# A change to a kernel

A Trainium2 kernel in Tile for eight cores. Each change is traced through the code before it is run; then its result is given, and at the end why.

## The reference

~~~python
import numpy as np
import jax
import jax.numpy as jnp
def _softmax(x, axis=-1):
    return jax.nn.softmax(x, axis=axis)
def _gelu(x):
    return jax.nn.gelu(x, approximate=True)
def _silu(x):
    return jax.nn.silu(x)
def _sigmoid(x):
    return jax.nn.sigmoid(x)
def _layernorm(x, axis=-1, eps=1e-5):
    m = jnp.mean(x, axis=axis, keepdims=True)
    v = jnp.var(x, axis=axis, keepdims=True)
    return (x - m) / jnp.sqrt(v + eps)
def _scatter_add(tgt, idx, src, axis=0):
    return tgt.at[idx].add(src)
def _segment_sum(src, seg, n):
    return jax.ops.segment_sum(src, seg, n)
kernel_name = 'mk_conv_preact_d1_conv_nchw768_fd60a1'
def setup_float32(seed: int = 0):
    np.random.seed(seed)
    _w = jnp.asarray
    def _rec_inputs():
        import jax
        import jax.numpy as jnp
        _gk = jax.random.key(0)
        x = -0.0001538 + 1 * jax.random.normal(jax.random.fold_in(_gk, 1), (8, 768, 32, 32), jnp.float32)
        return x
    x = _rec_inputs()
    def _L0_conv_setup():
        import jax, jax.numpy as jnp
        import numpy as np
        N_HEADS = 12
        D_EMBED = 768
        D_HEAD = D_EMBED // N_HEADS
        key = jax.random.key(0)
        k1, k2, k3, k4, k5 = jax.random.split(key, 5)
        b, c, h, w = (8, D_EMBED, 32, 32)
        scale = 1.0 / np.sqrt(D_EMBED)
        return {'x': jax.random.normal(k1, (b, c, h, w), dtype=jnp.float32), 'in_proj_w': jax.random.normal(k2, (3 * D_EMBED, D_EMBED), dtype=jnp.float32) * scale, 'in_proj_b': jax.random.normal(k3, (3 * D_EMBED,), dtype=jnp.float32) * 0.02, 'out_proj_w': jax.random.normal(k4, (D_EMBED, D_EMBED), dtype=jnp.float32) * scale, 'out_proj_b': jax.random.normal(k5, (D_EMBED,), dtype=jnp.float32) * 0.02}
    _L0_conv_all = _L0_conv_setup()
    _L0_conv_in = {k: v for k, v in _L0_conv_all.items() if k in ('in_proj_w', 'in_proj_b', 'out_proj_w', 'out_proj_b', )}
    del _L0_conv_all
    return {
        "x": x,
        "L0_conv_in_proj_w": _L0_conv_in["in_proj_w"],
        "L0_conv_in_proj_b": _L0_conv_in["in_proj_b"],
        "L0_conv_out_proj_w": _L0_conv_in["out_proj_w"],
        "L0_conv_out_proj_b": _L0_conv_in["out_proj_b"],
    }
def reference_float32(x, L0_conv_in_proj_w, L0_conv_in_proj_b, L0_conv_out_proj_w, L0_conv_out_proj_b):
    import jax
    import jax.numpy as jnp
    def _L0_conv_ref(x, in_proj_w, in_proj_b, out_proj_w, out_proj_b):
        import jax, jax.numpy as jnp
        import numpy as np
        N_HEADS = 12
        D_EMBED = 768
        D_HEAD = D_EMBED // N_HEADS
        b, c, h, w = x.shape
        s = h * w
        xs = x.reshape(b, c, s).transpose(0, 2, 1)
        qkv = xs @ in_proj_w.T + in_proj_b
        q, k, v = jnp.split(qkv, 3, axis=-1)
        q = q.reshape(b, s, N_HEADS, D_HEAD).transpose(0, 2, 1, 3)
        k = k.reshape(b, s, N_HEADS, D_HEAD).transpose(0, 2, 1, 3)
        v = v.reshape(b, s, N_HEADS, D_HEAD).transpose(0, 2, 1, 3)
        scores = jnp.einsum('bhqd,bhkd->bhqk', q, k) / jnp.sqrt(jnp.float32(D_HEAD))
        attn = jax.nn.softmax(scores, axis=-1)
        out = jnp.einsum('bhqk,bhkd->bhqd', attn, v)
        out = out.transpose(0, 2, 1, 3).reshape(b, s, c)
        out = out @ out_proj_w.T + out_proj_b
        return out.transpose(0, 2, 1).reshape(b, c, h, w)
    def _gn(v, G=32, eps=1e-5):
        B_, C_, H_, W_ = v.shape
        g = v.reshape(B_, G, C_ // G, H_, W_)
        m = jnp.mean(g, axis=(2, 3, 4), keepdims=True)
        s = jnp.var(g, axis=(2, 3, 4), keepdims=True)
        return ((g - m) / jnp.sqrt(s + eps)).reshape(v.shape)
    def _ln_c(v, eps=1e-6):
        m = jnp.mean(v, axis=1, keepdims=True)
        s = jnp.var(v, axis=1, keepdims=True)
        return (v - m) / jnp.sqrt(s + eps)
    def _ln_t(v, eps=1e-5):
        m = jnp.mean(v, axis=-1, keepdims=True)
        s = jnp.var(v, axis=-1, keepdims=True)
        return (v - m) / jnp.sqrt(s + eps)
    def _to_tokens(v):
        B_, C_, H_, W_ = v.shape
        return v.reshape(B_, C_, H_ * W_).transpose(0, 2, 1)
    def _from_tokens(t, like):
        B_, C_, H_, W_ = like.shape
        return t.transpose(0, 2, 1).reshape(B_, C_, H_, W_)
    x = x + _L0_conv_ref(_gn(x), L0_conv_in_proj_w, L0_conv_in_proj_b, L0_conv_out_proj_w, L0_conv_out_proj_b)
    return x
_drawn_inputs = setup_float32
def setup_float32(seed=0):
    import zlib
    import numpy as np
    out = dict(_drawn_inputs(seed))
    spreads = {}
    factors = {'L0_conv_in_proj_b': 2.841, 'L0_conv_out_proj_b': 2.783}
    for name, (base, spread) in spreads.items():
        noise = np.random.default_rng([zlib.crc32(name.encode()), seed]).standard_normal(out[name].shape)
        drawn = base * np.exp(spread * noise) if base else spread * noise
        out[name] = jnp.asarray(drawn.astype(out[name].dtype))
    for name, factor in factors.items():
        out[name] = (out[name] * factor).astype(out[name].dtype)
    return out
def setup_inputs():
    return {k: jnp.asarray(v).astype(jnp.bfloat16) for k, v in setup_float32(0).items()}
def reference(**inputs):
    out = reference_float32(**{k: v.astype(jnp.float32) for k, v in inputs.items()})
    return jax.tree.map(lambda v: v.astype(jnp.bfloat16), out)
~~~

## The kernel

This version passes the check below.

~~~python
from collections import deque
import concourse.bass as bass
from concourse import mybir
from concourse.libnrt import (
    PhysicalAddress,
    get_dma_mask_from_physical,
    logical_to_physical_core_id,
)
from concourse.masks import make_identity
F32 = mybir.dt.float32
BF16 = mybir.dt.bfloat16
AF = mybir.ActivationFunctionType
ALU = mybir.AluOpType
ET = mybir.EngineType
AX = mybir.AxisListType
NB, C, S = 8, 768, 1024
NCT = 6
NH, HD = 12, 64
NHP = 6
NKT = 8
QC = 256
NQC = S // QC
NU = 4
RING = 6
EPS = 1e-5
SAFE = 2.0**60
SQ_J = (2, 4, 5)
DVE_J = (0, 1, 3)
SUM_J = ((2, 512, 1024), (4, 0, 1024), (5, 0, 1024))
NWARM = (16, 8)
ORDER = """w5 w4 a0 q41 o2 o0 q00 a1 w3 q40 b1 w2 w1 k4 b0 o1 v01 q11 q31 k5 k3 q50 q30 v11 v31 v30 k0 k1 v21 q10 q51 k2 q20 q21 v00 v20 v10 q01"""
def input_shard_spec():
    return {}
def kernel(tc, ins, outs):
    nc = tc.nc
    x_d = ins["x"]
    w_in = ins["L0_conv_in_proj_w"]
    b_in = ins["L0_conv_in_proj_b"]
    w_out = ins["L0_conv_out_proj_w"]
    b_out = ins["L0_conv_out_proj_b"]
    out = outs[0]
    const = tc.sbuf_pool(name="const", bufs=1)
    with (
        const as const,
        tc.sbuf_pool(name="pring", bufs=RING) as pring,
        tc.sbuf_pool(name="work", bufs=2) as work,
        tc.tile_pool(name="recvd", bufs=1, space=bass.MemoryType.DRAM) as dpool,
        tc.psum_pool(name="psum", bufs=4) as psum,
    ):
        xt = const.tile([128, NCT, S], BF16, name="xt")
        xn = const.tile([128, NCT, S], BF16, name="xn")
        wt = const.tile([128, NCT, 3 * C], BF16, name="wt")
        wot = const.tile([128, NHP, NCT, 128], BF16, name="wot")
        kt = const.tile([128, NHP, S], BF16, name="kt")
        raw = const.tile([128, 18, C], BF16, name="raw")
        raw_o = const.tile([128, NCT, C], BF16, name="raw_o")
        qt = const.tile([128, NHP, S], BF16, name="qt")
        va = const.tile([128, NKT, NH, HD + 1], BF16, name="va")
        ident = const.tile([128, 128], BF16, name="ident")
        gmat = const.tile([128, 128], F32, name="gmat")
        bias_b = const.tile([18, 128], BF16, name="bias_b")
        bo_b = const.tile([128, NCT], BF16, name="bo_b")
        bias = const.tile([128, 18], F32, name="bias")
        bo = const.tile([128, NCT], F32, name="bo")
        stats = const.tile([128, 2 * len(DVE_J), 6], F32, name="stats")
        mv = const.tile([128, 2], F32, name="mv")
        pst = const.tile([128, 5, 2], F32, name="pst")
        gst = const.tile([128, 2], F32, name="gst")
        gsb = const.tile([128, 2], F32, name="gsb")
        rstd = const.tile([128, 1], F32, name="rstd")
        mhalf = const.tile([128, 1], F32, name="mhalf")
        nc.vector.memset(mhalf[:], -0.5)
        nc.vector.memset(pst[:, 4, 1:2], EPS * NCT / len(DVE_J))
        nbias = const.tile([128, 1], F32, name="nbias")
        rall = const.tile([128, NQC * NHP, 4], F32, name="rall")
        pid = nc.sync.partition_id()
        x_v = x_d.rearrange("b (p j) h w -> b p j (h w)", j=NCT)
        def load_w(t, n, eng):
            eng.dma_start(out=raw[:, t : t + n, :],
                          in_=w_in[t * 128 : (t + n) * 128, :].rearrange("(t p) c -> p t c", p=128))
        def load_x(j, n, eng, reg):
            eng.dma_start(out=xt[:, j : j + n, :],
                          in_=x_v[bass.ds(reg, 1), :, j : j + n, :].rearrange("b p j s -> (b p) j s"))
        load_w(6, 1, nc.scalar)
        load_w(0, 1, nc.scalar)
        for j in range(NCT):
            load_x(j, 1, nc.sync, pid)
        nc.gpsimd.dma_start(out=bias_b[:], in_=b_in.rearrange("(t p) -> t p", p=128))
        nc.gpsimd.dma_start(out=bo_b[:], in_=b_out.rearrange("(p j) -> p j", j=NCT))
        for w in ORDER.split():
            n = int(w[1])
            if w[0] == "w":
                load_w(6 + n, 1, nc.sync)
                load_w(n, 1, nc.sync)
            elif w[0] == "a":
                load_w(12 + 3 * n, 2, nc.sync)
            elif w[0] == "b":
                load_w(14 + 3 * n, 1, nc.sync)
        nc.sync.dma_start(out=raw_o[:], in_=w_out.rearrange("(p j) c -> p j c", j=NCT))
        make_identity(nc, ident[:])
        nc.gpsimd.memset(gmat[:], 0.25 * len(DVE_J) / NCT)
        gv = gmat[:].rearrange("p (a b) -> p a b", b=4)
        nc.gpsimd.affine_select(out=gv, in_=gv, pattern=[[-4, 32], [0, 4]], compare_op=ALU.is_ge,
                                fill=0.0, base=0, channel_multiplier=1)
        nc.gpsimd.affine_select(out=gv, in_=gv, pattern=[[4, 32], [0, 4]], compare_op=ALU.is_ge,
                                fill=0.0, base=3, channel_multiplier=-1)
        nc.gpsimd.memset(va[:, :, :, HD : HD + 1], 1.0)
        nc.gpsimd.tensor_copy(bo[:], bo_b[:])
        rows = (slice(0, 64), slice(64, 128))
        sync = mybir.DependencyInfo(mybir.DependencyClass.Sync, mybir.DependencyReason.DATA)
        def mm2(ks, a, lhsT, rhs, first, last):
            yield from passes(((0, ks), (1, ks)), a, lhsT, rhs, lambda p, k: p == 0 and first(k),
                              lambda p, k: p == 1 and last(k))
        def passes(seq, a, lhsT, rhs, first, last):
            fin = []
            was = None
            for p, ks in seq:
                if was not in (None, p):
                    yield
                    n = nc.tensor.nop()
                    for m in fin:
                        tc.add_manual_dep(n.ins, m.ins.name, sync, reason="row tiles swap banks")
                was = p
                for k in ks:
                    fin = []
                    for r in range(2):
                        b = r ^ p
                        fin.append(nc.tensor.matmul(a(k, b), lhsT=lhsT(k, r, b), rhs=rhs(k, r, b),
                                                    start=first(p, k), stop=last(p, k)))
        def mm6(a, n, lhsT, rhs):
            yield from mm2(range(NCT), lambda k, b: a[:, b, 0:n], lhsT, rhs, lambda k: k == 0, lambda k: k == NCT - 1)
        def acc_tile():
            return psum.tile([128, 2, 512], F32, name="acc", tag="ps")
        def acc_tile_b():
            return psum.tile([128, 2, 1024], BF16, name="accb", tag="ps")
        def wtrans(ts, cp=None):
            a = acc_tile_b()
            n = len(ts)
            for k, t in enumerate(ts):
                rv = raw[:, t, :].rearrange("p (c j) -> p j c", j=NCT)
                for j in range(NCT):
                    for r in range(2):
                        col = (k * NCT + j) * 64
                        nc.tensor.transpose(a[:, r, col : col + 64], rv[rows[r], j, :], ident[rows[r], rows[r]])
            for k, t in enumerate(ts):
                (cp or nc.vector.tensor_copy)(
                    wt[:, :, t * 128 : (t + 1) * 128].rearrange("p j (r o) -> p r j o", r=2),
                    a[:, :, k * 384 : (k + 1) * 384].rearrange("p r (j o) -> p r j o", j=NCT))
        def wotrans(js):
            a = acc_tile_b()
            for k, j in enumerate(js):
                for hp in range(NHP):
                    for r in range(2):
                        col = (k * NHP + hp) * 64
                        nc.tensor.transpose(
                            a[:, r, col : col + 64], raw_o[rows[r], j, hp * 128 : (hp + 1) * 128], ident[rows[r], rows[r]]
                        )
            for k, j in enumerate(js):
                nc.vector.tensor_copy(
                    wot[:, :, j, :].rearrange("p h (r o) -> p r h o", r=2),
                    a[:, :, k * 384 : (k + 1) * 384].rearrange("p r (h o) -> p r h o", h=NHP))
        def proj_k(hp):
            a = acc_tile()
            yield from mm6(a, 512,
                lambda j, r, b: wt[rows[r], j, C + hp * 128 : C + (hp + 1) * 128],
                lambda j, r, b: xn[rows[r], j, b * 512 : (b + 1) * 512])
            nc.vector.tensor_scalar(kt[:, hp, :], a[:].rearrange("p b s -> p (b s)"), bias[:, 6 + hp : 7 + hp], None, ALU.add)
        def proj_q(hp, half):
            a = acc_tile()
            s0 = half * 512
            yield from mm6(a, QC,
                lambda j, r, b: wt[rows[r], j, hp * 128 : (hp + 1) * 128],
                lambda j, r, b: xn[rows[r], j, s0 + b * QC : s0 + (b + 1) * QC])
            nc.vector.tensor_scalar(qt[:, hp, s0 : s0 + 512].rearrange("p (b s) -> p b s", b=2), a[:, :, 0:QC],
                                    bias[:, hp : hp + 1], None, ALU.add)
        def proj_v(st, half):
            a = acc_tile()
            o0 = 2 * C + half * 384
            yield from mm6(a, 384,
                lambda j, r, b: xn[rows[r], j, (st + b) * 128 : (st + b + 1) * 128],
                lambda j, r, b: wt[rows[r], j, o0 : o0 + 384])
            nc.vector.tensor_copy(va[:, st : st + 2, half * 6 : half * 6 + 6, 0:HD],
                                  a[:, :, 0:384].rearrange("p b (h d) -> p b h d", d=HD))
        ptiles = {}
        def score_unit(step, u):
            c, hp = step
            if u == 0:
                ptiles[step] = pring.tile([128, NU, 2, 2 * QC], BF16, name="pt", tag="pt")
            s = psum.tile([128, 2, 512], F32, name="sc", tag="ps")
            for k in range(2):
                for h in range(2):
                    nc.tensor.matmul(
                        s[:, h, k * QC : (k + 1) * QC],
                        lhsT=kt[rows[h], hp, (2 * u + k) * 128 : (2 * u + k + 1) * 128],
                        rhs=qt[rows[h], hp, c * QC : (c + 1) * QC], start=True, stop=True)
            nc.scalar.activation(ptiles[step][:, u, :, :], s[:, :, :], AF.Exp, scale=0.125)
        o_t = {}
        def av(step):
            c, hp = step
            if c not in o_t:
                o_t[c] = work.tile([128, 2, C], BF16, name="o_t", tag="o_t", bufs=NQC)
            p = ptiles.pop(step)
            a = acc_tile()
            early = NKT - 2 if step == (NQC - 1, NHP - 1) else NKT
            k1 = [(h, k) for h in range(2) for k in range(early)]
            k2 = [(h, k) for h in range(2) for k in range(early, NKT)]
            seq = ((0, k1), (1, k1 + k2), (0, k2)) if k2 else ((0, k1), (1, k1))
            yield from passes(seq,
                lambda i, b: a[:, b, i[0] * 65 : (i[0] + 1) * 65],
                lambda i, r, b: p[rows[r], i[1] // 2, i[0], (i[1] % 2) * QC + b * 128 : (i[1] % 2) * QC + (b + 1) * 128],
                lambda i, r, b: va[rows[r], i[1], 2 * hp + i[0], :],
                lambda q, i: q == 0 and i == (0, 0), lambda q, i: q == seq[-1][0] and i == seq[-1][1][-1])
            av4 = a[:, :, 0:130].rearrange("p q (h d) -> p q h d", d=65)
            rr = rall[:, c * NHP + hp, :].rearrange("p (q h) -> p q h", q=2)
            nc.vector.reciprocal(rr, av4[:, :, :, 64])
            nc.vector.tensor_tensor(
                o_t[c][:, :, hp * 128 : (hp + 1) * 128].rearrange("p q (h d) -> p q h d", d=HD),
                av4[:, :, :, 0:64], rr.unsqueeze(3).to_broadcast([128, 2, 2, 64]), ALU.mult)
        ot_t = {}
        def otrans(c, hps):
            if c not in ot_t:
                ot_t[c] = work.tile([128, NHP, QC], BF16, name="ot_t", tag="ot_t")
            a = acc_tile_b()
            for k, hp in enumerate(hps):
                for q in range(2):
                    for r in range(2):
                        col = (k * 2 + q) * 64
                        nc.tensor.transpose(
                            a[:, r, col : col + 64], o_t[c][rows[r], q, hp * 128 : (hp + 1) * 128], ident[rows[r], rows[r]])
            for k, hp in enumerate(hps):
                for r in range(2):
                    nc.vector.tensor_scalar(
                        ot_t[c][:, hp, :].rearrange("p (q r s) -> p r q s", q=2, r=2)[:, r],
                        a[:, r, k * 128 : (k + 1) * 128].rearrange("p (q s) -> p q s", q=2),
                        bias[:, 12 + hp : 13 + hp], None, ALU.add)
        y_t = {}
        def outproj(c, jp):
            if jp == 0:
                y_t[c] = work.tile([128, NCT, QC], BF16, name="y_t", tag="y_t")
            a = acc_tile()
            yield from mm6(a, QC,
                lambda hp, r, b: wot[rows[r], hp, 2 * jp + b, :],
                lambda hp, r, b: ot_t[c][rows[r], hp, :])
            emit_y(c, jp, a)
        def outproj_early(c, hold):
            y_t[c] = work.tile([128, NCT, QC], BF16, name="y_t", tag="y_t")
            hold[:] = [acc_tile()]
            yield from outproj_part(c, hold[0], ((0, range(NHP - 1)), (1, range(NHP - 1))))
        def outproj_late(c, hold):
            yield from outproj_part(c, hold[0], ((1, (NHP - 1,)), (0, (NHP - 1,))))
            emit_y(c, 0, hold[0])
        def outproj_part(c, a, seq):
            yield from passes(seq, lambda hp, b: a[:, b, 0:QC],
                lambda hp, r, b: wot[rows[r], hp, b, :],
                lambda hp, r, b: ot_t[c][rows[r], hp, :],
                lambda p, hp: p == 0 and hp == 0, lambda p, hp: p == 0 and hp == NHP - 1)
        def emit_y(c, jp, a):
            for b in range(2):
                j = 2 * jp + b
                nc.vector.scalar_tensor_tensor(
                    y_t[c][:, j, :], a[:, b, 0:QC], bo[:, j : j + 1],
                    xt[:, j, c * QC : (c + 1) * QC], ALU.add, ALU.add)
        out_v = out.rearrange("b (p j) h w -> b p j (h w)", j=NCT)
        recv_d = dpool.tile([128, 7, NCT * QC], BF16, name="recv_d")
        raw_r = raw[:, 0:14, :].rearrange("p (r a) c -> p r (a c)", r=7)
        wt_r = wt[:].rearrange("p j o -> p (j o)")[:, 0 : 7 * NCT * QC].rearrange("p (r a) -> p r a", r=7)
        recvs = [recv_d[:], raw_r, raw_r, wt_r]
        flag = const.tile([128, 1], F32, name="flag")
        flag2 = const.tile([128, 2], F32, name="flag2")
        flags = const.tile([128, 8], F32, name="flags")
        flag_i = const.tile([1, 1], mybir.dt.int32, name="flag_i")
        ones = const.tile([128, 1], F32, name="ones")
        nc.gpsimd.memset(flags[:], 0.0)
        nc.gpsimd.memset(ones[:], 1.0)
        coll = []
        def open_collective(c):
            last = c == NQC - 1
            cm = tc.collective(replica_groups=[list(range(8))], shared_outs=[recvs[c]] + [flags[:]] * last,
                               sems=NCT + 1 if last else 1, alternate_barrier_sems=True)
            coll[:] = [cm, cm.__enter__()]
        def close_collective():
            coll[0].__exit__(None, None, None)
        def to_root(sem, src, dst, store):
            cc = coll[1]
            for arm in tc.SwitchCoreId([ET.Pool, ET.SP], n=256):
                rank = arm.logical % 8
                root_l = arm.logical - rank
                def phys(lg):
                    return logical_to_physical_core_id(lg, arm.node_id_4, trn_type="TRN2")
                if rank:
                    pa = PhysicalAddress.from_phys(phys(root_l), node_id=arm.node_id_4)
                    mask = get_dma_mask_from_physical(arm.pa.phys, pa.phys)
                    cc.remote_dma(dst[:, rank - 1, :], src, remote_sem=sem,
                                  pid=pa.pnc, routing_id=pa.rid, dma_engine_mask=mask)
                else:
                    n = sum(
                        bin(get_dma_mask_from_physical(phys(root_l + r), arm.pa.phys)).count("1")
                        for r in range(1, 8)
                    )
                    cc.wait_entry_barrier(synchronizes=[dst])
                    cc.wait_inc(sem, n, acquire=[dst])
                    store()
        def gather(c, si, j0, nj):
            y = y_t[c]
            dst = recvs[c][:, :, j0 * QC : (j0 + nj) * QC]
            def store():
                ov = out_v[:, :, j0 : j0 + nj, c * QC : (c + 1) * QC]
                nc.sync.dma_start(out=ov[0], in_=y[:, j0 : j0 + nj, :])
                for j in range(nj):
                    nc.sync.dma_start(out=ov[1:8, :, j, :].rearrange("r p s -> p r s"),
                                      in_=dst[:, :, j * QC : (j + 1) * QC])
            to_root(coll[1].sems[si], y[:, j0 : j0 + nj, :].rearrange("p j s -> p (j s)"), dst, store)
        def gather_flags():
            r = rall[:].rearrange("p a b -> p (a b)")
            nc.vector.tensor_reduce(flag2[:, 0:1], r, AX.X, ALU.max)
            nc.vector.tensor_reduce(flag2[:, 1:2], r, AX.X, ALU.min)
            nc.vector.tensor_scalar(flag2[:, 0:1], flag2[:, 0:1], SAFE, None, ALU.is_gt)
            nc.vector.tensor_scalar(flag2[:, 1:2], flag2[:, 1:2], 1.0 / SAFE, None, ALU.is_lt)
            nc.vector.tensor_tensor(flag[:], flag2[:, 0:1], flag2[:, 1:2], ALU.add)
            to_root(coll[1].sems[NCT], flag[:], flags[:].unsqueeze(2)[:, 0:7, :],
                    lambda: nc.sync.dma_start(out=flags[:, 7:8], in_=flag[:]))
        def exact():
            nc.sync.dma_start(out=raw[:], in_=w_in.rearrange("(t p) c -> p t c", p=128))
            for t in range(18):
                a = psum.tile([128, NCT, 128], BF16, name="xa", tag="ps")
                rv = raw[:, t, :].rearrange("p (c j) -> p j c", j=NCT)
                for j in range(NCT):
                    nc.tensor.transpose(a[:, j, :], rv[:, j, :], ident[:])
                nc.vector.tensor_copy(wt[:, :, t * 128 : (t + 1) * 128], a[:])
            with tc.For_i(0, NB, 1) as b:
                nc.sync.dma_start(out=xt[:], in_=x_v[bass.ds(b, 1)].rearrange("b p j s -> (b p) j s"))
                st = work.tile([128, 2 * NCT, 6], F32, name="xst", tag="xst", bufs=1)
                sc = work.tile([128, 8], F32, name="xsc", tag="xsc", bufs=1)
                for i in range(2 * NCT):
                    nc.vector.bn_stats(st[:, i, :], xt[:, i // 2, (i % 2) * 512 : (i % 2) * 512 + 512])
                nc.vector.bn_aggr(sc[:, 0:2], st[:].rearrange("p a b -> p (a b)"))
                nc.vector.scalar_tensor_tensor(sc[:, 1:2], sc[:, 0:1], sc[:, 0:1], sc[:, 1:2], ALU.mult, ALU.add)
                g = psum.tile([128, 2], F32, name="xg", tag="ps")
                nc.tensor.matmul(g[:], lhsT=gmat[:], rhs=sc[:, 0:2], start=True, stop=True)
                nc.vector.tensor_scalar(sc[:, 2:4], g[:], NCT / len(DVE_J), None, ALU.mult)
                nc.vector.scalar_tensor_tensor(sc[:, 4:5], sc[:, 2:3], sc[:, 2:3], sc[:, 3:4], ALU.mult, ALU.subtract)
                nc.vector.tensor_scalar(sc[:, 5:6], sc[:, 4:5], -1.0, EPS, ALU.mult, ALU.add)
                nc.gpsimd.tensor_tensor(sc[:, 6:7], sc[:, 5:6], mhalf[:], ALU.pow)
                for j in range(NCT):
                    nc.vector.tensor_scalar(xn[:, j, :], xt[:, j, :], sc[:, 2:3], sc[:, 6:7], ALU.subtract, ALU.mult)
                for hp in range(NHP):
                    for dst, o0, bi in ((qt, 0, 0), (kt, C, 6)):
                        a = acc_tile()
                        for h in range(2):
                            for j in range(NCT):
                                nc.tensor.matmul(a[:, h, :], lhsT=wt[:, j, o0 + hp * 128 : o0 + (hp + 1) * 128],
                                                 rhs=xn[:, j, h * 512 : (h + 1) * 512], start=j == 0, stop=j == NCT - 1)
                        nc.vector.tensor_scalar(dst[:, hp, :], a[:].rearrange("p b s -> p (b s)"),
                                                bias[:, bi + hp : bi + hp + 1], None, ALU.add)
                for t in range(NKT):
                    a = acc_tile()
                    for h in range(2):
                        for j in range(NCT):
                            nc.tensor.matmul(a[:, h, 0:384], lhsT=xn[:, j, t * 128 : (t + 1) * 128],
                                             rhs=wt[:, j, 2 * C + h * 384 : 2 * C + (h + 1) * 384],
                                             start=j == 0, stop=j == NCT - 1)
                    nc.vector.tensor_copy(va[:, t, :, 0:HD].rearrange("p (a h) d -> p a h d", a=2),
                                          a[:, :, 0:384].rearrange("p a (h d) -> p a h d", d=HD))
                for c in range(NQC):
                    o = work.tile([128, 2, C], BF16, name="xo", tag="o_t", bufs=NQC)
                    for q in range(2):
                        for hd in range(NH):
                            hp, rw = hd // 2, rows[hd % 2]
                            s = acc_tile()
                            s0 = c * QC + q * 128
                            for h in range(2):
                                nc.tensor.matmul(s[:, h, :], lhsT=qt[rw, hp, s0 : s0 + 128],
                                                 rhs=kt[rw, hp, h * 512 : (h + 1) * 512], start=True, stop=True)
                            m = work.tile([128, 4], F32, name="xm", tag="xm")
                            nc.vector.tensor_reduce(m[:, 0:1], s[:].rearrange("p a b -> p (a b)"), AX.X, ALU.max)
                            nc.vector.tensor_scalar(m[:, 1:2], m[:, 0:1], -0.125, None, ALU.mult)
                            p = pring.tile([128, 2, S], BF16, name="xp", tag="pt")
                            nc.scalar.activation(p[:, 0, :], s[:].rearrange("p a b -> p (a b)"), AF.Exp,
                                                 scale=0.125, bias=m[:, 1:2], accum_out=m[:, 2:3])
                            nc.vector.reciprocal(m[:, 3:4], m[:, 2:3])
                            a = psum.tile([128, NKT, 128], BF16, name="xpt", tag="ps")
                            for k in range(NKT):
                                nc.tensor.transpose(a[:, k, :], p[:, 0, k * 128 : (k + 1) * 128], ident[:])
                            nc.vector.tensor_copy(p[:, 1, :], a[:].rearrange("p k q -> p (k q)"))
                            u = psum.tile([128, HD], F32, name="xu", tag="ps")
                            for k in range(NKT):
                                nc.tensor.matmul(u[:], lhsT=p[:, 1, k * 128 : (k + 1) * 128], rhs=va[:, k, hd, 0:HD],
                                                 start=k == 0, stop=k == NKT - 1)
                            nc.vector.tensor_scalar(o[:, q, hd * HD : (hd + 1) * HD], u[:], m[:, 3:4], None, ALU.mult)
                    ot = work.tile([128, NHP, QC], BF16, name="xot", tag="ot_t")
                    for hp in range(NHP):
                        a = psum.tile([128, QC], BF16, name="xoa", tag="ps")
                        for q in range(2):
                            nc.tensor.transpose(a[:, q * 128 : (q + 1) * 128], o[:, q, hp * 128 : (hp + 1) * 128], ident[:])
                        nc.vector.tensor_scalar(ot[:, hp, :], a[:], bias[:, 12 + hp : 13 + hp], None, ALU.add)
                    y = work.tile([128, NCT, QC], BF16, name="xy", tag="y_t")
                    for j in range(NCT):
                        a = psum.tile([128, QC], F32, name="xya", tag="ps")
                        for hp in range(NHP):
                            nc.tensor.matmul(a[:], lhsT=wot[:, hp, j, :], rhs=ot[:, hp, :],
                                             start=hp == 0, stop=hp == NHP - 1)
                        nc.vector.scalar_tensor_tensor(y[:, j, :], a[:], bo[:, j : j + 1],
                                                       xt[:, j, c * QC : (c + 1) * QC], ALU.add, ALU.add)
                    nc.sync.dma_start(out=out_v[bass.ds(b, 1), :, :, c * QC : (c + 1) * QC].rearrange("b p j s -> (b p) j s"),
                                      in_=y[:])
        def plan():
            P = 0.263
            static = []
            ready = {("w", 0): 0.0}
            def add(key, deps, cost, dve, fn, *a):
                static.append((key, deps, cost, dve, lambda: fn(*a)))
            def add_k(hp):
                add(("k", hp), [("w", hp)], 12 * P, 1.2, proj_k, hp)
            def add_q(hp, c):
                add(("q", hp, c), [("w", hp)], 6 * P, 0.65, proj_q, hp, c)
            def add_v(st, half):
                add(("v", st, half), [("wv", half)], 9 * P, 0.9, proj_v, st, half)
            def add_w(hp):
                add(("w", hp), [("raw", f"w{hp}")], 0.55, 1.0, wtrans, (6 + hp, hp))
            at = -4.4
            for w in ORDER.split():
                if w[0] in "wab":
                    at += 0.6 * {"w": 2, "a": 2, "b": 1}[w[0]]
                    ready["raw", w] = at
            ready["raw", "o"] = at + 3.6
            for w in ORDER.split():
                n = [int(d) for d in w if d.isdigit()]
                if w[0] == "k":
                    add_k(*n)
                elif w[0] == "q":
                    add_q(*n)
                elif w[0] == "v":
                    add_v(2 * n[0], n[1])
                elif w[0] == "w":
                    add_w(*n)
                elif w[0] == "a":
                    add(("wv0", n[0]), [("raw", w)], 0.55, 1.0, wtrans, (12 + 3 * n[0], 13 + 3 * n[0]))
                elif w[0] == "b":
                    add(("wv", n[0]), [("wv0", n[0]), ("raw", w)], 0.3, 0.5, wtrans, (14 + 3 * n[0],))
                else:
                    add(("wo", n[0]), [("raw", "o")], 0.55, 1.0, wotrans, (2 * n[0], 2 * n[0] + 1))
            steps = [(c, hp) for c in range(NQC) for hp in range(NHP)]
            units = deque()
            cand = []
            avq = []
            post = deque()
            t = 0.0
            dve_free = 0.0
            act = [0.0]
            ps = [0.0] * 4
            nps = 0
            AHEAD = 1
            av_done = 0
            extra = 0
            av_left = {c: set(range(NHP)) for c in range(NQC)}
            issued_steps = 0
            ACT = 0.92
            LAT = 0.25
            def unit_at(s, u):
                c, hp = s
                if u == 0 and issued_steps - av_done >= RING:
                    return None
                r = [ready.get(("q", hp, c // 2)), ready.get(("k", hp))]
                return None if None in r else max(r + [ps[nps % 4], act[0] - AHEAD])
            def deps_at(deps, slot=True):
                r = [ready.get(d) for d in deps]
                return None if None in r else max(r + [ps[nps % 4]] * slot)
            def issue_unit():
                nonlocal t, issued_steps, nps
                s, u = units.popleft()
                if u == 0:
                    issued_steps += 1
                score_unit(s, u)
                t += 2 * P / 2
                act[0] = max(act[0], t + LAT) + ACT
                ps[nps % 4] = act[0] + LAT
                nps += 1
                if u == NU - 1:
                    avq.append((act[0] + LAT, s))
            def next_unit():
                nonlocal extra
                if not units:
                    for s in steps:
                        if s[0] and ("k", NHP - 1) not in ready and extra >= 7:
                            break
                        if s[0] == NQC - 1 and steps[0][0] < s[0]:
                            break
                        r = unit_at(s, 0)
                        if r is not None and r <= max(t, ps[nps % 4], act[0] - AHEAD):
                            units.extend((s, u) for u in range(NU))
                            steps.remove(s)
                            extra += s[0] > 0
                            break
                        if r is not None:
                            cand.append(r)
                return unit_at(*units[0]) if units else None
            def start(item):
                nonlocal t, nps
                key, cost, dve, fn = item
                g = fn()
                if key == "late":
                    slot = hold_slot.pop()
                else:
                    slot = nps % 4
                    ps[slot] = 1e9
                    nps += 1
                if g is None:
                    t += cost
                    done(item, slot)
                    return None
                next(g)
                t += cost / 2
                return item, slot, g
            def done(item, slot):
                nonlocal dve_free
                dve_free = max(dve_free, t + LAT) + item[2]
                ps[slot] = dve_free + LAT
                key = item[0]
                if isinstance(key, tuple):
                    ready[key] = dve_free + LAT
                if isinstance(key, tuple) and key[0] == "av":
                    c, hp = key[1:]
                    av_left[c].remove(hp)
                    if c == NQC - 1:
                        post_last(hp)
                    elif not av_left[c] & set(range(hp // 3 * 3, hp // 3 * 3 + 3)):
                        post_half(c, hp // 3, not av_left[c])
            def finish(run):
                nonlocal t
                item, slot, g = run
                for _ in g:
                    pass
                t += item[1] / 2
                if item[0] == "early":
                    hold_slot.append(slot)
                else:
                    done(item, slot)
            hold = []
            hold_slot = []
            def post_half(c, half, last):
                post.append(([("av", c, 3 * half + i) for i in range(3)], ("ot", c, half), 0.3, 0.6,
                             lambda: otrans(c, range(3 * half, 3 * half + 3))))
                if last:
                    for jp in range(3):
                        def f(jp=jp):
                            yield from outproj(c, jp)
                            if jp == 2:
                                gather(c, 0, 0, NCT)
                                close_collective()
                                open_collective(c + 1)
                        post.append(([("ot", c, 0), ("ot", c, 1), ("wo", 0), ("wo", 1), ("wo", 2)],
                                     None, 6 * P, 0.7, f))
            def post_last(hp):
                c = NQC - 1
                for part, hps in enumerate(((0, 1, 2), (3, 4), (5,))):
                    if hp in hps and not av_left[c] & set(hps):
                        post.append(([("av", c, h) for h in hps], ("ot", c, part), 0.1 * len(hps), 0.2 * len(hps),
                                     lambda hps=hps: otrans(c, hps)))
                if hp == NHP - 2:
                    post.append(([("ot", c, 0), ("ot", c, 1), ("wo", 0), ("wo", 1), ("wo", 2)],
                                 "early", 5 * P, 0, lambda: outproj_early(c, hold)))
                if hp == NHP - 1:
                    for jp in range(3):
                        def f(jp=jp):
                            yield from outproj(c, jp) if jp else outproj_late(c, hold)
                            for i in range(2):
                                gather(c, 2 * jp + i, 2 * jp + i, 1)
                            if jp == 0:
                                gather_flags()
                        post.append(([("ot", c, 2)], None if jp else "late", 6 * P if jp else P, 0.7, f))
            def choose(r):
                nonlocal av_done
                if post and post[0][1] == "early" and (steps or len(units) > 1 or static):
                    r0 = None
                else:
                    r0 = post and deps_at(post[0][0], post[0][1] != "late")
                hungry = r is None and act[0] - t < 2.0 and issued_steps - av_done < RING
                if post and r0 is not None:
                    if r0 <= t:
                        return post.popleft()[1:]
                    cand.append(r0)
                for kind in ("static", "av") if hungry else ("av", "static"):
                    if kind == "static":
                        for i, it in enumerate(static[:10]):
                            r = deps_at(it[1])
                            if r is not None and r <= t:
                                del static[i]
                                return (it[0],) + it[2:]
                            if r is not None:
                                cand.append(r)
                        continue
                    for i, (at, s) in enumerate(avq):
                        r = deps_at([("v", st, s[1] // 3) for st in range(0, NKT, 2)])
                        if r is not None:
                            r = max(r, at - 0.9 * (s == (NQC - 1, NHP - 1)))
                            if r <= t:
                                del avq[i]
                                av_done += 1
                                return ("av",) + s, 1.07, 0.45, lambda: av(s)
                            cand.append(r)
                return None
            def unit_now():
                r = next_unit()
                if r is not None and r <= t:
                    issue_unit()
                    return True, r
                if r is not None:
                    cand.append(r)
                return False, r
            open_runs = deque()
            while steps or units or avq or post or static or open_runs:
                cand.clear()
                did, r = unit_now()
                if did:
                    while unit_now()[0]:
                        pass
                    if open_runs:
                        finish(open_runs.popleft())
                    continue
                item = choose(r) if len(open_runs) < 2 else None
                if item is not None:
                    prev = open_runs.popleft() if open_runs else None
                    run = start(item)
                    if run is not None:
                        open_runs.append(run)
                    if prev is not None:
                        finish(prev)
                    continue
                if open_runs:
                    t += 0.15
                    finish(open_runs.popleft())
                    continue
                t = max(t + 0.01, min(cand))
            print("planned", t, act[0], dve_free)
        with tc.manual_schedule(engines={ET.PE}):
            open_collective(0)
            wtrans((6, 0), nc.scalar.copy)
            wgt = 1.0 / (len(DVE_J) * S)
            for i, j in enumerate(SQ_J):
                nc.scalar.activation(kt[:, j, :], xt[:, j, :], AF.Square, scale=wgt**0.5,
                                     accum_out=pst[:, 1 + i, 1:2])
                if i == 0:
                    nc.scalar.activation(qt[:, j, 0:512], xt[:, j, 0:512], AF.Identity, scale=wgt,
                                         accum_out=pst[:, 4, 0:1])
            for j in range(NCT):
                if j in DVE_J:
                    for h in range(2):
                        nc.vector.bn_stats(stats[:, 2 * DVE_J.index(j) + h, :], xt[:, j, h * 512 : (h + 1) * 512])
                else:
                    i = SQ_J.index(j)
                    _, lo, hi = SUM_J[i]
                    nc.vector.tensor_scalar(xn[:, j, lo:hi], xt[:, j, lo:hi], wgt, None, ALU.mult, ALU.add,
                                            accum_out=pst[:, 1 + i, 0:1])
            nc.vector.bn_aggr(mv[:], stats[:].rearrange("p a b -> p (a b)"))
            nc.vector.tensor_copy(pst[:, 0, 0:1], mv[:, 0:1])
            nc.vector.scalar_tensor_tensor(
                pst[:, 0, 1:2], mv[:, 0:1], mv[:, 0:1], mv[:, 1:2], ALU.mult, ALU.add)
            warm = psum.tile([128, 2, 512], F32, name="warm", tag="ps")
            b_ps = psum.tile([128, 18], BF16, name="b_ps", tag="ps")
            nc.tensor.transpose(b_ps[:], bias_b[:], ident[0:18, 0:18])
            def keep_warm(n):
                for i in range(n):
                    for r in range(2):
                        nc.tensor.matmul(warm[:, r, :], lhsT=ident[rows[r], :], rhs=raw[rows[r], 6, 0:512],
                                         start=True, stop=True)
            keep_warm(NWARM[0])
            g_ps = psum.tile([128, 5, 2], F32, name="g_ps", tag="ps")
            nc.tensor.matmul(g_ps[:], lhsT=gmat[:], rhs=pst[:], start=True, stop=True)
            keep_warm(NWARM[1])
            nc.vector.tensor_reduce(gst[:], g_ps[:].rearrange("p g t -> p t g"), AX.X, ALU.add)
            nc.vector.scalar_tensor_tensor(gsb[:, 0:1], gst[:, 0:1], gst[:, 0:1], gst[:, 1:2], ALU.mult, ALU.subtract)
            nc.vector.tensor_scalar(gsb[:, 1:2], gsb[:, 0:1], -1.0, None, ALU.mult)
            nc.gpsimd.tensor_tensor(rstd[:], gsb[:, 1:2], mhalf[:], ALU.pow)
            nc.vector.scalar_tensor_tensor(nbias[:], gst[:, 0:1], -1.0, rstd[:], ALU.mult, ALU.mult)
            for j in range(NCT):
                if j in (2, 5):
                    nc.scalar.activation(xn[:, j, :], xt[:, j, :], AF.Identity, scale=rstd[:], bias=nbias[:])
                else:
                    nc.vector.tensor_scalar(xn[:, j, :], xt[:, j, :], gst[:, 0:1], rstd[:], ALU.subtract, ALU.mult)
            nc.vector.tensor_copy(bias[:], b_ps[:])
            plan()
            close_collective()
        nc.vector.tensor_reduce(flag2[:, 0:1], flags[:], AX.X, ALU.max)
        f_ps = psum.tile([1, 1], F32, name="f_ps", tag="ps")
        nc.tensor.matmul(f_ps[:], lhsT=flag2[:, 0:1], rhs=ones[:], start=True, stop=True)
        nc.vector.tensor_scalar(flag_i[:], f_ps[:], 0.0, None, ALU.is_gt)
        unsafe = nc.values_load(flag_i[0:1, 0:1], min_val=0, max_val=1)
        with tc.If(unsafe > 0):
            exact()
~~~

## The check

Each version is built for the chip and then run in the instruction-level simulator with its race detector on. The run must end, and the outputs must be finite and agree with the reference within bounds. A version can fail by a data race, a semaphore race, a deadlock, NaN or inf, wrong values, a read of memory that it has not written, or a refusal by the build. The simulator fills memory that was never written with NaN and refuses most reads of bytes that still belong to an earlier tile. Tile gives a tile its slot at its first write; tiles of one tag take their slots in the order in which the code first writes them, while other ready work may be reordered; a deadlock over slots is found when the kernel is built.

## Change 1, to the kernel above

~~~diff
--- before.py
+++ after.py
@@ -115,8 +115,9 @@
             fin = []
             was = None
             for p, ks in seq:
+                if was is not None:
+                    yield
                 if was not in (None, p):
-                    yield
                     n = nc.tensor.nop()
                     for m in fin:
                         tc.add_manual_dep(n.ins, m.ins.name, sync, reason="row tiles swap banks")
@@ -204,7 +205,7 @@
             early = NKT - 2 if step == (NQC - 1, NHP - 1) else NKT
             k1 = [(h, k) for h in range(2) for k in range(early)]
             k2 = [(h, k) for h in range(2) for k in range(early, NKT)]
-            seq = ((0, k1), (1, k1 + k2), (0, k2)) if k2 else ((0, k1), (1, k1))
+            seq = ((0, k1), (1, k1), (1, k2), (0, k2)) if k2 else ((0, k1), (1, k1))
             yield from passes(seq,
                 lambda i, b: a[:, b, i[0] * 65 : (i[0] + 1) * 65],
                 lambda i, r, b: p[rows[r], i[1] // 2, i[0], (i[1] % 2) * QC + b * 128 : (i[1] % 2) * QC + (b + 1) * 128],
@@ -234,6 +235,9 @@
                         a[:, r, k * 128 : (k + 1) * 128].rearrange("p (q s) -> p q s", q=2),
                         bias[:, 12 + hp : 13 + hp], None, ALU.add)
         y_t = {}
+        order = []
+        def after(a, b):
+            tc.add_manual_dep(a.ins, b.ins.name, sync, reason="order on the engine")
         def outproj(c, jp):
             if jp == 0:
                 y_t[c] = work.tile([128, NCT, QC], BF16, name="y_t", tag="y_t")
@@ -242,10 +246,13 @@
                 lambda hp, r, b: wot[rows[r], hp, 2 * jp + b, :],
                 lambda hp, r, b: ot_t[c][rows[r], hp, :])
             emit_y(c, jp, a)
-        def outproj_early(c, hold):
+        def last_av(hold):
+            c = NQC - 1
             y_t[c] = work.tile([128, NCT, QC], BF16, name="y_t", tag="y_t")
             hold[:] = [acc_tile()]
-            yield from outproj_part(c, hold[0], ((0, range(NHP - 1)), (1, range(NHP - 1))))
+            g = [av((c, NHP - 1)), outproj_part(c, hold[0], ((0, range(NHP - 1)), (1, range(NHP - 1))))]
+            for i in (1, 0, 1, 0, 0, 0):
+                next(g[i], None)
         def outproj_late(c, hold):
             yield from outproj_part(c, hold[0], ((1, (NHP - 1,)), (0, (NHP - 1,))))
             emit_y(c, 0, hold[0])
@@ -257,9 +264,9 @@
         def emit_y(c, jp, a):
             for b in range(2):
                 j = 2 * jp + b
-                nc.vector.scalar_tensor_tensor(
+                order.append(nc.vector.scalar_tensor_tensor(
                     y_t[c][:, j, :], a[:, b, 0:QC], bo[:, j : j + 1],
-                    xt[:, j, c * QC : (c + 1) * QC], ALU.add, ALU.add)
+                    xt[:, j, c * QC : (c + 1) * QC], ALU.add, ALU.add))
         out_v = out.rearrange("b (p j) h w -> b p j (h w)", j=NCT)
         recv_d = dpool.tile([128, 7, NCT * QC], BF16, name="recv_d")
         raw_r = raw[:, 0:14, :].rearrange("p (r a) c -> p r (a c)", r=7)
@@ -276,7 +283,7 @@
         def open_collective(c):
             last = c == NQC - 1
             cm = tc.collective(replica_groups=[list(range(8))], shared_outs=[recvs[c]] + [flags[:]] * last,
-                               sems=NCT + 1 if last else 1, alternate_barrier_sems=True)
+                               sems=NCT + 1 if last else 3, alternate_barrier_sems=True)
             coll[:] = [cm, cm.__enter__()]
         def close_collective():
             coll[0].__exit__(None, None, None)
@@ -312,8 +319,8 @@
             to_root(coll[1].sems[si], y[:, j0 : j0 + nj, :].rearrange("p j s -> p (j s)"), dst, store)
         def gather_flags():
             r = rall[:].rearrange("p a b -> p (a b)")
-            nc.vector.tensor_reduce(flag2[:, 0:1], r, AX.X, ALU.max)
-            nc.vector.tensor_reduce(flag2[:, 1:2], r, AX.X, ALU.min)
+            after(nc.vector.tensor_reduce(flag2[:, 0:1], r, AX.X, ALU.max), order[-1])
+            after(nc.vector.tensor_reduce(flag2[:, 1:2], r, AX.X, ALU.min), order[-1])
             nc.vector.tensor_scalar(flag2[:, 0:1], flag2[:, 0:1], SAFE, None, ALU.is_gt)
             nc.vector.tensor_scalar(flag2[:, 1:2], flag2[:, 1:2], 1.0 / SAFE, None, ALU.is_lt)
             nc.vector.tensor_tensor(flag[:], flag2[:, 0:1], flag2[:, 1:2], ALU.add)
@@ -504,6 +511,14 @@
                     slot = nps % 4
                     ps[slot] = 1e9
                     nps += 1
+                if key == ("av", NQC - 1, NHP - 1):
+                    hold_slot.append(slot)
+                    slot = nps % 4
+                    ps[slot] = 1e9
+                    nps += 1
+                if key == "late":
+                    finish((item, slot, g))
+                    return None
                 if g is None:
                     t += cost
                     done(item, slot)
@@ -531,10 +546,7 @@
                 for _ in g:
                     pass
                 t += item[1] / 2
-                if item[0] == "early":
-                    hold_slot.append(slot)
-                else:
-                    done(item, slot)
+                done(item, slot)
             hold = []
             hold_slot = []
             def post_half(c, half, last):
@@ -544,8 +556,8 @@
                     for jp in range(3):
                         def f(jp=jp):
                             yield from outproj(c, jp)
+                            gather(c, jp, 2 * jp, 2)
                             if jp == 2:
-                                gather(c, 0, 0, NCT)
                                 close_collective()
                                 open_collective(c + 1)
                         post.append(([("ot", c, 0), ("ot", c, 1), ("wo", 0), ("wo", 1), ("wo", 2)],
@@ -556,9 +568,6 @@
                     if hp in hps and not av_left[c] & set(hps):
                         post.append(([("av", c, h) for h in hps], ("ot", c, part), 0.1 * len(hps), 0.2 * len(hps),
                                      lambda hps=hps: otrans(c, hps)))
-                if hp == NHP - 2:
-                    post.append(([("ot", c, 0), ("ot", c, 1), ("wo", 0), ("wo", 1), ("wo", 2)],
-                                 "early", 5 * P, 0, lambda: outproj_early(c, hold)))
                 if hp == NHP - 1:
                     for jp in range(3):
                         def f(jp=jp):
@@ -570,10 +579,7 @@
                         post.append(([("ot", c, 2)], None if jp else "late", 6 * P if jp else P, 0.7, f))
             def choose(r):
                 nonlocal av_done
-                if post and post[0][1] == "early" and (steps or len(units) > 1 or static):
-                    r0 = None
-                else:
-                    r0 = post and deps_at(post[0][0], post[0][1] != "late")
+                r0 = deps_at(post[0][0], post[0][1] != "late") if post else None
                 hungry = r is None and act[0] - t < 2.0 and issued_steps - av_done < RING
                 if post and r0 is not None:
                     if r0 <= t:
@@ -590,12 +596,16 @@
                                 cand.append(r)
                         continue
                     for i, (at, s) in enumerate(avq):
-                        r = deps_at([("v", st, s[1] // 3) for st in range(0, NKT, 2)])
+                        final = s == (NQC - 1, NHP - 1)
+                        r = deps_at([("ot", NQC - 1, 0), ("ot", NQC - 1, 1)] + [("wo", w) for w in range(3)] if final else
+                                    [("v", st, s[1] // 3) for st in range(0, NKT, 2)])
                         if r is not None:
-                            r = max(r, at - 0.9 * (s == (NQC - 1, NHP - 1)))
+                            r = max(r, at - 1.9 * final)
                             if r <= t:
                                 del avq[i]
                                 av_done += 1
+                                if final:
+                                    return ("av",) + s, 1.07 + 5 * P, 0.45, lambda: last_av(hold)
                                 return ("av",) + s, 1.07, 0.45, lambda: av(s)
                             cand.append(r)
                 return None
@@ -680,7 +690,7 @@
             nc.vector.tensor_copy(bias[:], b_ps[:])
             plan()
             close_collective()
-        nc.vector.tensor_reduce(flag2[:, 0:1], flags[:], AX.X, ALU.max)
+        after(nc.vector.tensor_reduce(flag2[:, 0:1], flags[:], AX.X, ALU.max), order[-1])
         f_ps = psum.tile([1, 1], F32, name="f_ps", tag="ps")
         nc.tensor.matmul(f_ps[:], lhsT=flag2[:, 0:1], rhs=ones[:], start=True, stop=True)
         nc.vector.tensor_scalar(flag_i[:], f_ps[:], 0.0, None, ALU.is_gt)
~~~

### Trace

1. Hunks in order.
 - `passes` yields between all `seq` entries. The `nop` and its dependencies still come only on a change of `p`.
 - `av` splits `(1, k1 + k2)` into two entries for step (3, 5). PSUM tag "ps".
 - `order` and `after` are new helpers for manual dependencies.
 - `outproj_early` becomes `last_av`, which interleaves the final `av` with the early output projection. It takes two "ps" tiles and y_t[3].
 - `emit_y` records its vector instructions.
 - Collectives 0 to 2 get 3 semaphores instead of 1.
 - `gather_flags` and the final reduce on `flag2` get ordering edges.
 - Planner: two slots for the final av, `late` finished inside `start`, the "early" item removed, three gathers of two `j` each for c < 3, and new dependencies for the final av.

2. Generators in `last_av`. `g[0]` is the av with seq ((0,k1),(1,k1),(1,k2),(0,k2)); `g[1]` has two entries, hp 0..4. The order (1,0,1,0,0,0) runs by hand:
 - g1 emits its p=0 pass on `hold[0]` and stops at the yield.
 - g0 emits (0,k1), 12 keys, and stops.
 - g1 emits the nop and p=1 and ends.
 - g0 emits the nop and (1,k1) and stops.
 - g0 resumes with `was == p`, so no nop, emits (1,k2) and stops.
 - g0 emits the nop and (0,k2), then the reciprocal and multiply, and ends.
 Are six calls enough for both to be exhausted? g0 has four entries and gets four calls, g1 two and two. `next(g[i], None)` absorbs StopIteration. Nothing is left unemitted.

3. PSUM conflicts between row tiles. Row tile r writes bank `b = r ^ p`. Could an av pass and an outproj pass meet in one bank? They are two "ps" tiles of two banks each, so their banks are disjoint. Within each tile a swap of p has a nop with a Sync dependency on `fin`, the last key's two matmuls. The Trainium skill's TensorE page states that matmuls start and complete in program order, so the last pair covers the earlier ones. From (1,k1) to (1,k2) the mapping is unchanged, so no swap occurs. `hold` ends early on p=1 and `outproj_late` starts with `((1, (NHP - 1,)), (0, ...))`: the same mapping, then a nop.

4. Accumulation flags. In av, `q == 0 and i == (0, 0)` is true only in (0,k1), because k2 holds (0,6),(0,7),(1,6),(1,7). That one start matmul per bank clears the whole bank's bits; columns 65..129 then overwrite first and add later. In `outproj_part`, `p == 0 and hp == 0` occurs once in the early part and never in the late part. The late hp=5 adds to the held sum. No second start hits either tile, so the sums stay complete.

5. Slots of tag "ps" (4). First writes go hold, then av, matching the creation order, since the body of `av` runs at its first `next`. `start` books slot n for hold (`hold_slot.append(slot)`) and n+1 for av. Only `ps[nps % 4]` was tested for the first. Could the second belong to a run still open, whose second half comes later on PE? That would be a cycle if no other slot could come free. The final av needs ("ot",3,0) and ("ot",3,1). ("ot",3,1) needs av (3,3) and (3,4) done. Starting that otrans pops and finishes any previous run, and an otrans returns None, so `open_runs` is empty afterwards. Post is FIFO, so every c=2 output projection was started before. Static is empty too, since all q, k and v fed earlier steps and `wo` is demanded. No open run can hold the second slot.

6. In the planner's count, after the final av: otrans of hp 5 takes n+2, `late` reuses n, jp=1 takes n+3, jp=2 takes n+4, which is hold's slot. In that count hold must be released before that. `if key == "late": finish(...)` emits late's matmuls and `emit_y` wholly before jp=1 and jp=2, so the release depends only on earlier work.

7. Can the planner stall with an empty `cand`, making `min(cand)` raise? Final av's deps are None only while earlier avs or otrans items are queued; those supply candidates. Once the posts drain the deps exist. `post_last(5)` queues part 2 and three `f`, all on ("ot",3,2). `hold` and `finish` are defined in `plan` before the loop runs.

8. Reads of the early projection: ot_t[3] hp 0..4, written by otrans parts (0,1,2) and (3,4), both emitted before the final av is picked; `wot` needs all three `wo`, which the new deps list. The held matmuls read no hp 5. The av's k2 keys read unit 3 of `ptiles`, whose activation was issued before the step entered `avq`. Starting 1.9 early only makes PE wait.

9. Gathers for c < 3. `gather(c, jp, 2 * jp, 2)`: jp=0 gives columns 0..512, jp=1 512..1024, jp=2 1024..1536 of recvs[c], ending exactly at NCT*QC=1536. `sems[jp]` is 0..2 against 3. `ov[1:8, :, j, :]` runs j=0,1, all within j0+nj=6 at most. Each (c, j) is stored once. y_t[c] j pairs are those `emit_y(c, jp, a)` just wrote.

10. Order of gathers: two open runs could exist, jp=0 and jp=1. `start` of the next emits its first half, then `finish(prev)`; the deque is FIFO, so gather 0 comes before 1, 1 before 2, and `close_collective` only after gather 2.

11. Semaphores. Does a wait see another gather's increments? Each gather has its own semaphore, the root waits for `n`, the sum of the seven masks' bits, and each sender posts once on it. Several gathers in one collective already occur for c=3, with sems 0..5 and NCT. Raw_r is shared by collectives 1 and 2; `shared_outs=[recvs[c]]` at open and `wait_entry_barrier(synchronizes=[dst])` cover its reuse, and the stores of all three gathers precede the open of the next. How semaphores are recycled at exit is not printed; this stays the residual risk.

12. Could the root's SP or Pool block in a wait that a sender needs released? Senders need the entry of the eight cores, given at open, and their own compute. Input loads on sync were issued before any gather. No cycle shows.

13. Manual edges. `after(a, b)` makes a depend on b, the same direction as the nop's. In `gather_flags`, `order[-1]` is the jp=0 second add, already emitted; the final one is jp=2's. Both point backwards, on the vector queue. rall is full by then, as the reciprocal of (3,5) was emitted in `last_av`.

14. Weighing: the riskiest new access is the pair of interleaved accumulations with four matmul passes in flight. The per-tile `nop` dependencies with `b = r ^ p`, and the empty `open_runs` from step 5, close it. Left open are the unseen semaphore handling of three-gather collectives and edges that cross switch arms. No printed line leads to a failure, so the forecast is a pass.

Verdict before the run: it passes the check (chance of passing: 80 in 100).

### Result

The version passed the check.

## Why change 1 passed

A near version produced NaN or inf:

~~~text
concourse.bass_interp.WorkerFailure: Worker process crashed during simulation: 3 (exit code 1), 8 (exit code 1)
Worker 3 raised bass_rust.NonfiniteError: accb_7417 has 16384 nan elements, 100%
(The other workers' errors are in this exception's `raised`, and on stderr.)
~~~

From that version to this one:

~~~diff
--- before.py
+++ after.py
@@ -252,5 +252,5 @@
             hold[:] = [acc_tile()]
             g = [av((c, NHP - 1)), outproj_part(c, hold[0], ((0, range(NHP - 1)), (1, range(NHP - 1))))]
-            for i in (1, 0, 1, 0, 0):
+            for i in (1, 0, 1, 0, 0, 0):
                 next(g[i], None)
         def outproj_late(c, hold):
~~~

`last_av` drives two generators by hand, so everything after a generator's last yield is emitted only if the list of calls is long enough. With `if was is not None: yield`, `passes` stops between any two entries, even where the row-tile mapping does not change. The final `av` has four entries, `((0, k1), (1, k1), (1, k2), (0, k2))`, so it needs four `next` calls; `outproj_part` has two entries and needs two. The tuple `(1, 0, 1, 0, 0, 0)` supplies exactly these.

The near version's `(1, 0, 1, 0, 0)` resumes `av` three times. It stays at the yield after `(1, k2)`: pass `(0, k2)`, the `reciprocal` and the multiply into `o_t[c][:, :, hp * 128 : (hp + 1) * 128]` are never emitted. `o_t` has `bufs=NQC`, so the last step's columns keep the NaN fill. `otrans` transposes them into an `accb` tile.

The message's 16384 elements, all NaN, fit the 128 × 128 operand of one `tensor_scalar` read, `a[:, r, k * 128 : (k + 1) * 128]`; that this instruction raised it is likely, as the message names the tile and a count but no instruction. The deciding rule is plain generator behaviour in the code; the NaN fill is the checker's.

The trace in hindsight. The forecast was right. Step 2 decided it: "g0 has four entries and gets four calls, g1 two and two" is recounted as correct, and the near version with three calls to `av` fails on this count.

Two details are wrong, and neither changes the verdict. Step 8 says that the early projection's `wot` needs all three `wo`; `outproj_part` reads `wot[rows[r], hp, b, :]` with `b` 0 or 1, which `("wo", 0)` alone writes, so the new dependencies are stricter than those reads require. Step 14 says "four matmul passes in flight"; `last_av` emits six passes, four from `av` and two from `outproj_part`. It also ranks that interleaving as closed by the nops and the empty `open_runs`, while the risk that the near run exposes is closed by step 2.

Steps 11 and 14 rested partly on unprinted semaphore handling and marked it open; the run shows that it holds in the simulator and settles nothing about the chip.

To carry over. When a change adds yields to a generator that is resumed by a fixed list of `next` calls, count the resumes each generator needs to reach the code after its last pass, because a shortage raises nothing: the generator just stays at its yield.
